# A change to a kernel

A Trainium2 kernel in raw Bass. Each change is traced through the code before it is run; then its result is given, and at the end why.

## The inputs

From the reference program:

~~~python
kernel_name = 'mk_prb_d2_jaxref_r4_de5c35'
~~~

The reference program's inputs, by name, type and shape:

~~~text
L0_attn_x: float32 [8, 512, 256]
L0_attn_Wq: float32 [256, 1024]
L0_attn_Wk: float32 [256, 1024]
L0_attn_Wv: float32 [256, 1024]
L0_attn_Wproj: float32 [1024, 256]
L0_attn_q_rms_w: float32 [64]
L0_attn_k_rms_w: float32 [64]
L0_attn_omega: float32 [16]
L0_attn_u: float32 [16, 64]
L0_ffn_gate_w: float32 [32, 256]
L0_ffn_gate_b: float32 [32]
L0_ffn_w1: float32 [32, 257, 1024]
L0_ffn_w2: float32 [32, 1025, 256]
L1_attn_W_K: float32 [256, 256]
L1_attn_W_V: float32 [256, 256]
L1_attn_W1: float32 [64, 256]
L1_attn_W2: float32 [256, 64]
L1_attn_m1: float32 [64, 256]
L1_attn_m2: float32 [256, 64]
L1_ffn_router_w: float32 [16, 256]
L1_ffn_router_b: float32 [16]
L1_ffn_w1: float32 [1024, 256]
L1_ffn_b1: float32 [1024]
L1_ffn_w2: float32 [256, 1024]
L1_ffn_b2: float32 [256]
~~~

## The kernel

This version passes the check below. Parts that the changes do not touch are left out, as marked.

~~~python
import math
from collections import namedtuple
from contextlib import ExitStack
import concourse.bass as bass
import concourse.mybir as mybir
F32 = mybir.dt.float32
F32R = mybir.dt.float32r
U32 = mybir.dt.uint32
ALU = mybir.AluOpType
ACT = mybir.ActivationFunctionType
AX = mybir.AxisListType
P = 128
# ... lines 13 to 16 left out
    def __init__(self, ctx, nc, name, per, unit=1):
        self.per, self.unit = per, unit
        self.sem = ctx.enter_context(nc.semaphore(name))
    def at(self, turn, n=None):
        n = self.per if n is None else n
        return max(turn * (self.per * self.unit) + n * self.unit, 0)
# ... lines 23 to 25 left out
        self.sem = ctx.enter_context(nc.semaphore(name))
# ... lines 27 to 31 left out
def share(nc, ctx, name, *sets):
    out, most = [], 0
    for tiles in sets:
        with ExitStack() as inner:
            out.append({n: inner.enter_context(nc.sbuf_tensor(n, shape, dt)) for n, shape, dt in tiles})
        most = max(most, sum(-(-math.prod(shape[1:]) // 8) * 8 for _, shape, _ in tiles))
    ctx.enter_context(nc.sbuf_tensor(name, [P, most], F32))
    return out
# ... lines 40 to 42 left out
def build(nc, t, out):
    x_in = t["L0_attn_x"]
    B, T, C = x_in.shape
    NT = T // P
    KC = C // P
    H, D = t["L0_attn_u"].shape
    HP = H // 2
    E = t["L0_ffn_gate_w"].shape[0]
    F = t["L0_ffn_w1"].shape[2]
    NB = t["L1_ffn_router_w"].shape[0]
    HID = t["L1_ffn_w1"].shape[0]
    HC = HID // P
    M1 = t["L1_attn_W1"].shape[0]
    TOPK = NB // 4
    GRP = P // E
    assert (B, T, C, H, D, E, F) == (8, 512, 256, 16, 64, 32, 1024) and GRP == 4
    scratch = lambda name, shape, dt=F32: nc.dram_tensor(name, shape, dt, kind="Internal").ap()
# ... lines 60 to 63 left out
    eo_d = scratch("eo_d", (E, P, C))
    with ExitStack() as whole:
        def sb_in(ctx):
            return lambda name, shape, dt=F32: ctx.enter_context(nc.sbuf_tensor(name, shape, dt))
        def banks(ctx, n, name):
            return [ctx.enter_context(nc.psum_tensor(f"{name}{i}", [P, 512], F32)) for i in range(n)]
        sb = sb_in(whole)
        ident = sb("ident", [P, P])
# ... lines 72 to 90 left out
def attention_constants(g, ctx):
    KC, HP, NT, T, C, H, D = (g[k] for k in ("KC", "HP", "NT", "T", "C", "H", "D"))
    sb = g["sb_in"](ctx)
    W = 3 * P + 2
    n = KC * HP * W
    NB, HC, M1 = g["NB"], g["HC"], g["M1"]
    wide = [P, KC, HP, W]
    first, second = share(
        g["nc"], ctx, "area_w",
        (("w_hi", wide, F32R), ("w_lo", wide, F32R)),
        (("up_hi", [P, KC, HC, P], F32R), ("up_lo", [P, KC, HC, P], F32R),
# ... lines 102 to 104 left out
         ("sp", [P, HC, P], F32), ("spread", [P, HC, P], F32R), ("shutT", [P, 2, T], F32R),
         ("m1T", [P, KC, M1], F32), ("rT", [P, KC, NB], F32), ("number", [P, NB], F32)))
# ... lines 107 to 113 stand in the diff
        wp_lo=sb("wp_lo", [P, HP, C], F32R),
# ... lines 115 to 125 left out
    KC, C, HC, M1, NB = (g[k] for k in ("KC", "C", "HC", "M1", "NB"))
    sb = g["sb_in"](ctx)
# ... lines 128 to 132 left out
def routing_tiles(g):
    NT, C, KC, E, T, H, D = (g[k] for k in ("NT", "C", "KC", "E", "T", "H", "D"))
    SLOTS = 3
    return (
# ... lines 137 to 159 left out
        ("pick", [E, 2, T], F32),
# ... lines 161 to 167 stand in the diff
        ("e0", [P, H], F32),
        ("l0", [P, H], F32),
        ("gk", [P, KC, H], F32),
        ("qk_w", [P, 2], F32))
def route_tokens(nc, t, g, ctx, tiles, bank):
    B, T, C, NT, KC, E, H, D = (g[k] for k in ("B", "T", "C", "NT", "KC", "E", "H", "D"))
    ident, merged, half = g["ident"], g["merged"], g["half"]
# ... lines 175 to 179 left out
    SLOTS = 3
    gate_in, gT_hi, gT_lo, gate_b, stats, mv, var, rstd, shift, xT_hi, xT_lo = (tiles[k] for k in (
        "gate_in", "gT_hi", "gT_lo", "gate_b", "stats", "mv", "var", "rstd", "shift", "xT_hi", "xT_lo"))
# ... lines 183 to 196 stand in the diff
    topped, nmax_done, left_done, rden_done = ev("topped", 1), ev("nmax_done", 1), ev("left_done", 1), ev("rden_done", 1)
    kept_done, pick_done, merged_done, pickT_done = (
# ... lines 199 to 210 stand in the diff
        def get(b):
            eng.dma_start(x[b % SLOTS][:, :, :], t["L0_attn_x"][b].rearrange("(n p) c -> p n c", p=P)).then_inc(load[b % SLOTS].sem, 16)
        get(0)
        eng.dma_start(gate_in[:, :], t["L0_ffn_gate_w"]).then_inc(gate_load.sem, 16)
# ... lines 215 to 226 stand in the diff
                eng.dma_start(xnT_hi_d[b], xT_hi[:, b % 2, :, :].bitcast(F32)).then_inc(store[b % 2].sem, 16)
                eng.dma_start(xnT_lo_d[b], xT_lo[:, b % 2, :, :].bitcast(F32)).then_inc(store[b % 2].sem, 16)
        def put_pick(b):
# ... lines 230 to 239 stand in the diff
        for u in range(2):
            eng.wait_ge(store[u].sem, store[u].at(B // 2 - 2))
            eng.wait_ge(store_p[u].sem, store_p[u].at(B // 2 - 1))
    def tensor(eng, early):
        eng.wait_ge(gate_load.sem, gate_load.at(0))
# ... lines 245 to 250 stand in the diff
            for k in range(KC):
# ... lines 252 to 254 left out
        def gate(b):
            x_hi, x_lo = split_of(b, c_hi, xT_hi), split_of(b, c_lo, xT_lo)
            eng.wait_ge(gate_copied.sem, gate_copied.at(0))
            eng.wait_ge(logits_done.sem, logits_done.at(b - 1))
            start = True
            for k in range(KC):
                eng.wait_ge(lo_done.sem, lo_done.at(b, k + 1))
                for w, a in ((gT_hi, x_lo), (gT_lo, x_hi), (gT_hi, x_hi)):
                    m = eng.matmul(bL[0:E, :], w[:, k, :], a[:, k, :], start=start,
                                   stop=(k == KC - 1 and w is gT_hi and a is x_hi))
                    start = False
# ... lines 266 to 297 stand in the diff
                eng.dma_start(qk_w[rows, i:i + 1], t[name].unsqueeze(1)).then_inc(qk_load.sem, 16)
# ... lines 299 to 315 left out
        def copy_logits(b):
# ... lines 317 to 320 left out
            eng.activation(logits[:, b % 2, :], bL[0:E, :], ACT.Identity, bias=gate_b[:, 0:1]).then_inc(logits_done.sem, 1)
        def exp(b):
            eng.wait_ge(nmax_done.sem, nmax_done.at(b))
            eng.wait_ge(pick_done.sem, pick_done.at(b - 1))
# ... lines 325 to 339 stand in the diff
# ... lines 340 to 342 left out
        for b in range(B):
# ... lines 344 to 356 stand in the diff
                eng.wait_ge(e_exp.sem, e_exp.at(0))
# ... lines 358 to 365 stand in the diff
            u = b % SLOTS
            eng.wait_ge(var_done.sem, var_done.at(b))
            eng.wait_ge(xn_done.sem, xn_done.at(b - SLOTS))
            eng.tensor_tensor(rstd[:, u, :], var[:, u, :], half[:, 0:NT], ALU.pow).then_inc(rstd_done.sem, 1)
            eng.tensor_scalar(mv[:, u, :, 0], mv[:, u, :, 0], -1.0, None, ALU.mult).then_inc(rstd_done.sem, 1)
# ... lines 371 to 380 stand in the diff
        for h in range(H):
            eng.memset(slope[:, h:h + 1], slopes[h]).then_inc(slopes_done.sem, 1)
        eng.wait_ge(mask_set.sem, mask_set.at(0))
        eng.affine_select(out=mask[:, T - P:T], in_=mask[:, T - P:T], compare_op=ALU.is_ge,
                          fill=NEG, base=0, pattern=[[-1, P]], channel_multiplier=1).then_inc(cleared.sem, 1)
# ... lines 386 to 400 left out
        for b in range(B):
# ... lines 402 to 408 stand in the diff
    def vector(eng, early):
        def moments(b):
            u = b % SLOTS
            eng.wait_ge(load[u].sem, load[u].at(b // SLOTS))
# ... lines 413 to 432 left out
        def weigh(b):
# ... lines 434 to 436 left out
            eng.scalar_tensor_tensor(left[:, :], left[:, :], LOWEST / 2, expd[:, :],
                                     ALU.is_le, ALU.mult).then_inc(kept_done.sem, 1)
            eng.wait_ge(rden_done.sem, rden_done.at(b))
            eng.wait_ge(kept_done.sem, kept_done.at(b))
# ... lines 441 to 471 stand in the diff
                eng.wait_ge(gk_hi.sem, gk_hi.at(k))
                eng.tensor_tensor(w_lo[:, k, :, 3 * P:], src, w_hi[:, k, :, 3 * P:].bitcast(F32), ALU.subtract).then_inc(gk_split.sem, 1)
        def finish_omega():
            eng.wait_ge(e_log.sem, e_log.at(0))
# ... lines 476 to 489 left out
        eng.tensor_tensor(gT_lo[:, :, :], grid, gT_hi[:, :, :].bitcast(F32), ALU.subtract).then_inc(gate_copied.sem, 1)
# ... lines 491 to 510 stand in the diff
# ... lines 511 to 522 left out
def attend(nc, t, out, g):
    B, T, C, NT, KC, H, D, HP, E, F, GRP = (g[k] for k in (
        "B", "T", "C", "NT", "KC", "H", "D", "HP", "E", "F", "GRP"))
    merged, eo_d = g["merged"], g["eo_d"]
    FW = F // GRP
    NF = FW // P
    NTURN = B * HP
    assert E * 2 == NTURN
    HC, M1, NB = g["HC"], g["M1"], g["NB"]
    ident = g["ident"]
# ... lines 533 to 540 left out
    with ExitStack() as ctx:
        sb = g["sb_in"](ctx)
# ... lines 543 to 546 left out
        ss = sb("ssq", [P, NT * 4])
# ... lines 548 to 551 left out
# ... lines 552 to 559 stand in the diff
# ... lines 560 to 579 left out
        area_w2 = scores["area_w2"]
# ... lines 581 to 583 left out
        eo = hidT[:, :, :].rearrange("p f q -> p (f q)")
        bank = g["banks"](ctx, 8, "at")
        bQ, bR, bS = bank[0:2], bank[2:5], bank[5:8]
        bY, bX, bH = bS
        bP = (bS, [bR[2], bR[0], bR[1]])
# ... lines 589 to 595 left out
        ev = lambda name, per, unit=1: Signal(ctx, nc, name, per, unit)
# ... lines 597 to 600 left out
        pe_q, pe_t, pe_s, pe_y, pe_o = ev("pe_q", NT), ev("pe_t", 3), ev("pe_s", 8), ev("pe_y", 1), ev("pe_o", 4)
        pe_p0, pe_p1 = ev("pe_p0", 3), ev("pe_p1", 3)
        pe_h, pe_hT, pe_eo = ev("pe_h", 1), ev("pe_hT", 1), ev("pe_eo", 1)
        raw_A, squared, r0_done, gate_exp = ev("raw_A", NT - 1), ev("squared", 1), ev("r0_done", 2), ev("gate_exp", 2)
        q_hi_done, k_hi_done, kaug_done, exp_done = ev("q_hi_done", 1), ev("k_hi_done", 1), ev("kaug_done", 1), ev("p_exp", 8)
        pt0_A, pt1_A, y_hi_done, hid_done = ev("pt0_A", 2), ev("pt1_A", 2), ev("y_hi_done", 1), ev("hid_done", 1)
# ... lines 607 to 617 left out
        prep_hi, prep_done, spread_set, prepared = ev("prep_hi", 1), ev("prep_done", 1), ev("spread_set", 5), ev("prepared", 1)
        def begins_in(s):
            return 2 * (s // 4) + s % 4 if s < NTURN and s % 4 < 2 else None
        def ends_in(s):
            return 2 * (s // 4) + s % 4 - 2 if s < NTURN and s % 4 >= 2 else None
        l2 = g["l2_weights"]
        up_hi, up_lo, downT_hi, downT_lo = (l2[k] for k in ("up_hi", "up_lo", "downT_hi", "downT_lo"))
        readT_hi, readT_lo, spread, shutT = (l2[k] for k in ("readT_hi", "readT_lo", "spread", "shutT"))
# ... lines 626 to 635 stand in the diff
                jobs.append(((up_hi[:, k, h:h + 4, :], up_lo[:, k, h:h + 4, :]), P,
# ... lines 637 to 644 left out
        wide = [n for n in range(len(jobs)) if len(jobs[n][0]) == 2]
# ... lines 646 to 659 stand in the diff
        with nc.Block() as block:
            @block.sync
            def _(eng):
# ... lines 663 to 673 left out
                def load_w2(m):
                    eng.wait_ge(pe_eo.sem, pe_eo.at(m - 1))
                    eng.dma_start(w2[:, :, :], t["L0_ffn_w2"][m, 0:F, :].rearrange("(j p) c -> p j c", p=P)).then_inc(w2_load.sem, 16)
                    eng.wait_ge(eo_done.sem, eo_done.at(m - 1))
                    eng.dma_start(bias2[0:E, :], t["L0_ffn_w2"][m, F, :].partition_broadcast(E)).then_inc(bias2_load.sem, 16)
                def store_eo(m):
                    eng.wait_ge(eo_done.sem, eo_done.at(m))
                    eng.dma_start(eo_d[m], eo).then_inc(eo_store.sem, 16)
# ... lines 682 to 690 left out
                for s in range(NTURN + 1):
# ... lines 692 to 705 left out
                    if s == NTURN - HP - 1:
                        eng.wait_ge(pe_q.sem, pe_q.at(NTURN - HP - 1))
# ... lines 708 to 710 left out
# ... lines 711 to 727 stand in the diff
# ... lines 728 to 736 left out
            def _(eng):
                def project(j, n):
                    if n == 0:
                        eng.wait_ge(xT_load[(j // HP) % 2].sem, xT_load[(j // HP) % 2].at(j // HP // 2 - 1))
                        eng.wait_ge(raw_A.sem, raw_A.at(j - 1, 2))
                    elif n == 1:
                        eng.wait_ge(raw_A.sem, raw_A.at(j - 1, 3))
                    elif n == 2:
                        eng.wait_ge(raw_D.sem, raw_D.at(j))
                    else:
                        eng.wait_ge(raw_A.sem, raw_A.at(j, 1))
                    start = True
                    for k in range(KC):
                        for a, w in ((xT_lo, w_hi), (xT_hi, w_lo), (xT_hi, w_hi)):
                            m = eng.matmul(bQ[n % 2][:, 0:W], a[:, (j // HP) % 2, k, n * P:(n + 1) * P], w[:, k, j % HP, :],
                                           start=start, stop=(k == KC - 1 and a is xT_hi and w is w_hi))
                            start = False
                    m.then_inc(pe_q.sem, 1)
# ... lines 755 to 849 left out
                def output(b, n):
# ... lines 851 to 855 left out
# ... lines 856 to 862 stand in the diff
                                           start=(h == 0 and y is yT_lo), stop=(h == HP - 1 and y is yT_hi and w is wp_hi))
                    m.then_inc(pe_o.sem, 1)
                def prepare(s, slot):
                    for n in jobs_at.get((s, slot), ()):
                        dst, width, srcs = jobs[n]
# ... lines 868 to 875 left out
                        if srcs is None:
# ... lines 877 to 885 stand in the diff
                                rows, cols = src.shape
                                m = eng.transpose(bQ[n % 2][0:cols, i * width:(i + 1) * width], src, ident[0:rows, 0:rows])
                        m.then_inc(pe_prep.sem, 1)
                def early(b, i):
# ... lines 890 to 904 stand in the diff
                project(1, 2)
# ... lines 906 to 949 left out
            def _(eng):
                def take_raw(j, n):
                    eng.wait_ge(pe_q.sem, pe_q.at(j, n + 1))
                    if n == 1:
                        eng.wait_ge(v_done.sem, v_done.at(j - 2))
                        eng.wait_ge(norm_done.sem, norm_done.at(j - 2))
                        eng.wait_ge(gate_in.sem, gate_in.at(j - 2))
                    eng.activation(raw[:, j % 2, n, :], bQ[n % 2][:, 0:W], ACT.Copy).then_inc(raw_A.sem, 1)
# ... lines 958 to 963 left out
                def rsqrt(j):
                    eng.wait_ge(ssd.sem, ssd.at(j))
                    eng.activation(lnv[:, :], ss[:, :], ACT.Ln).then_inc(r0_done.sem, 1)
                    eng.wait_ge(newton.sem, newton.at(j - 1))
                    eng.wait_ge(r0_done.sem, r0_done.at(j, 1))
                    eng.activation(r0[:, :], lnv[:, :], ACT.Exp, scale=-0.5).then_inc(r0_done.sem, 1)
                def gate(j):
                    eng.wait_ge(gate_in.sem, gate_in.at(j))
                    eng.wait_ge(gate_g.sem, gate_g.at(j - 1))
                    eng.activation(ge[:, :, :], ge[:, :, :], ACT.Exp).then_inc(gate_exp.sem, 1)
                    eng.wait_ge(gate_exp.sem, gate_exp.at(j, 1))
                    eng.activation(gp[:, :, :], ge[:, :, :], ACT.Ln, bias=1.0).then_inc(gate_exp.sem, 1)
# ... lines 976 to 1009 left out
                def prepare(s, slot):
                    for n in jobs_at.get((s, slot), ()):
                        if n in wide:
# ... lines 1013 to 1027 stand in the diff
                copy_k(0)
# ... lines 1029 to 1079 left out
            def _(eng):
                def take_raw(j):
                    eng.wait_ge(pe_q.sem, pe_q.at(j, 1))
                    eng.wait_ge(v_done.sem, v_done.at(j - 2))
                    eng.wait_ge(squared.sem, squared.at(j - 2))
                    eng.tensor_copy(raw[:, j % 2, 0, :], bQ[0][:, 0:W]).then_inc(raw_D.sem, 1)
# ... lines 1086 to 1107 left out
                def gate(j):
                    eng.wait_ge(gate_exp.sem, gate_exp.at(j))
                    eng.scalar_tensor_tensor(gl[:, :, :], gl[:, :, :], 0.0, gp[:, :, :], ALU.max, ALU.add).then_inc(gate_g.sem, 1)
# ... lines 1111 to 1175 left out
                def prepare(s, slot):
                    for n in jobs_at.get((s, slot), ()):
                        dst = jobs[n][0]
                        eng.wait_ge(pe_prep.sem, pe_prep.at(n))
                        if n in wide:
                            eng.wait_ge(prep_hi.sem, prep_hi.at(wide.index(n)))
# ... lines 1182 to 1188 stand in the diff
                def early(b, i):
                    if b == B - 1:
                        take_raw(0)
# ... lines 1192 to 1303 left out
def second_layer(nc, t, out, g):
    B, T, C, NT, KC, E, NB, HC, M1, TOPK, GRP, F = (g[k] for k in (
        "B", "T", "C", "NT", "KC", "E", "NB", "HC", "M1", "TOPK", "GRP", "F"))
    ident, half, pick_d, x1_d, eo_d, ctx = (g[k] for k in ("ident", "half", "pick_d", "x1_d", "eo_d", "ctx"))
    rb, b1, b2, rT, number, spread, shutT = (g[k] for k in ("rb", "b1", "b2", "rT", "number", "spread", "shutT"))
    back_hi, back_lo = g["back_hi"], g["back_lo"]
    up_hi, up_lo, downT_hi, downT_lo, readT_hi, readT_lo = (g[k] for k in (
        "up_hi", "up_lo", "downT_hi", "downT_lo", "readT_hi", "readT_lo"))
    xT_hi, xT_lo = g["c_hi"], g["c_lo"]
    bF, bR, bU, bD, bMem = (g[k] for k in ("bF", "bR", "bU", "bD", "bMem"))
    x1_stored, prepared = g["x1_stored"], g["prepared"]
    N = NT * C
    area = g["area_raw"]
    xr = area[:, 0:N].rearrange("p (n c) -> p n c", n=NT)
# ... lines 1318 to 1323 stand in the diff
    xn = area[:, 0:N].rearrange("p (n c) -> p n c", n=NT)
# ... lines 1325 to 1328 left out
    at = 0
# ... lines 1330 to 1339 left out
    idxf = piece(NT * 8).rearrange("p (n i) -> p n i", n=NT)
# ... lines 1341 to 1346 stand in the diff
    xT_done, mem_done, relu_done = ev("xT_done3", 2), ev("mem_done", 1), ev("relu_done", HC)
# ... lines 1348 to 1353 left out
    def get_x(eng, b):
        eng.wait_ge(x1_stored.sem, x1_stored.at(b))
        eng.dma_start(xr[:, :, :], x1_d[b].rearrange("(n p) c -> p n c", p=P)).then_inc(load.sem, load.unit)
        for j in range(GRP):
# ... lines 1358 to 1364 stand in the diff
    def sync(eng):
        def put(b):
            eng.wait_ge(out_done.sem, out_done.at(b))
            eng.dma_start(out[b].rearrange("(n p) c -> p n c", p=P), xo[:, :, :]).then_inc(store.sem, store.unit)
# ... lines 1369 to 1376 left out
# ... lines 1377 to 1387 stand in the diff
# ... lines 1388 to 1474 left out
        for b in range(B - 1):
# ... lines 1476 to 1481 stand in the diff
# ... lines 1482 to 1498 left out
        def turn(b):
            memory(b)
            relu(b, range(0, 3))
# ... lines 1502 to 1507 stand in the diff
# ... lines 1508 to 1513 left out
    def gpsimd(eng):
        for b in range(0, B):
            eng.wait_ge(var_done.sem, var_done.at(b))
# ... lines 1517 to 1522 stand in the diff
            for i in range(2):
                eng.wait_ge(pe_add.sem, pe_add.at(b, i + 1))
# ... lines 1525 to 1605 left out
        def turn(b):
# ... lines 1607 to 1611 left out
# ... lines 1612 to 1617 stand in the diff
# ... lines 1618 to 1643 left out
~~~

## The check

Each version is built for the chip and then run in the instruction-level simulator with its race detector on. The run must end, and the outputs must be finite and agree with the reference within bounds. A version can fail by a data race, a semaphore race, a deadlock, NaN or inf, wrong values, a read of memory that it has not written, or a refusal by the build. The simulator fills memory that was never written with NaN and refuses most reads of bytes that still belong to an earlier tile.

## Change 1, to the kernel above

~~~diff
--- before.py
+++ after.py
@@ -107,7 +107,8 @@
     tokens, early = share(
         g["nc"], ctx, "area_c",
         (("c_hi", [P, 2, KC, T], F32R), ("c_lo", [P, 2, KC, T], F32R)),
-        (("w1n0", [P, HC // 2, C], F32), ("between", [P, KC, T], F32), ("w1n1", [P, HC // 2, C], F32)))
+        (("w1n0", [P, HC // 2, C], F32), ("small_n", [P, KC * T], F32), ("w1n1", [P, HC // 2, C], F32),
+         ("router_n", [P, C], F32)))
     return dict(
         first, W=W, l2_weights=second,
         wp_hi=sb("wp_hi", [P, HP, C], F32R),
@@ -161,7 +162,9 @@
         ("pickT", [P, NT, E], F32),
         ("raw_w", [P, KC, 3, H * D], F32),
         ("u_in", [P, H, D], F32),
-        ("kw", [P, D], F32),
+        ("u_blk", [P, H // 2, 2], F32),
+        ("u_sq", [P, H // 2, 2], F32),
+        ("u_half", [P, H // 2], F32),
         ("ss", [P, H], F32),
         ("slope", [P, H], F32),
         ("om", [P, H], F32),
@@ -183,14 +186,17 @@
     x, xn = [tiles[f"x_in{u}"] for u in range(SLOTS)], [tiles[f"xn_{u}"] for u in range(SLOTS)]
     logits, top8, left, nmax, expd, den, rden, pick, pickT = (tiles[k] for k in (
         "logits", "top8", "left", "nmax", "expd", "den", "rden", "pick", "pickT"))
-    raw_w, u_in, kw, tmp, ss, slope, om, e0, l0, gk, qk_w, qaug32 = (tiles[k] for k in (
-        "raw_w", "u_in", "kw", "tmp", "ss", "slope", "om", "e0", "l0", "gk", "qk_w", "qaug32"))
+    raw_w, u_in, u_blk, u_sq, u_half, tmp, ss, slope, om, e0, l0, gk, qk_w, qaug32 = (tiles[k] for k in (
+        "raw_w", "u_in", "u_blk", "u_sq", "u_half", "tmp", "ss", "slope", "om", "e0", "l0", "gk", "qk_w", "qaug32"))
+    per = H // 2
+    wkT = [tile[:, i * per:(i + 1) * per, :].rearrange("p h d -> p (h d)") for tile in (tmp, u_in) for i in range(2)]
+    u8, ones = wkT[3][0:per, 0:P], wkT[3][:, P:2 * P]
     bT, bL, bP, bM = (bank[2:4], bank[4:6]), bank[6], bank[7][:, 0:P], bank[7][:, P:]
     ev = lambda name, per, unit=1: Signal(ctx, nc, "r_" + name, per, unit)
     gate_load, gate_t, gate_copied = ev("gate_load", 2, 16), ev("gate_t", 1), ev("gate_copied", 2)
     load = [ev(f"load{u}", 1, 16) for u in range(SLOTS)]
     store, store_p = [ev(f"store{u}", 2, 16) for u in range(2)], [ev(f"store_p{u}", 1, 16) for u in range(2)]
-    u_load, qk_load, w_load = ev("u_load", 3, 16), ev("qk_load", 4, 16), ev("w_load", 3, 16)
+    u_load, qk_load, k_load, w_load = ev("u_load", 2, 16), ev("qk_load", 4, 16), ev("k_load", 1, 16), ev("w_load", 2, 16)
     stat, agg, var_done = ev("stat", NT), ev("agg", NT), ev("var_done", 1)
     rstd_done, shift_done = ev("rstd_done", 2), ev("shift_done", 1)
     xn_done, hi_done, lo_done = ev("xn_done", NT), ev("hi_done", KC), ev("lo_done", KC)
@@ -199,12 +205,16 @@
         ev("kept_done", 1), ev("pick_done", 1), ev("merged_done", 1), ev("pickT_done", 1))
     pe_xT, pe_gate, pe_pickT, pe_merged = ev("pe_xT", KC), ev("pe_gate", 1), ev("pe_pickT", 1), ev("pe_merged", 1)
     logits_done, exp_done, w_hi_done, w_lo_done = ev("logits_done", 1), ev("exp_done", 1), ev("w_hi_done", 1), ev("w_lo_done", 1)
-    u_sq, u_ss, u_kw, u_max, e_in, e_exp, e_log = (
-        ev(n, 1) for n in ("u_sq", "u_ss", "u_kw", "u_max", "e_in", "e_exp", "e_log"))
-    u_rs, slopes_done, mask_set, small, gk_mul, gk_sum = (
-        ev("u_rs", 1), ev("slopes_done", H), ev("mask_set", 1), ev("small", 5), ev("gk_mul", 1), ev("gk_sum", 1))
+    pe_key, u_placed, wk_copied, u_max, e_in, e_exp, e_log = (
+        ev("pe_key", 7), ev("u_placed", 6), ev("wk_copied", 1), ev("u_max", 1), ev("e_in", 1), ev("e_exp", 1), ev("e_log", 1))
+    turned_u, turned_wk, summed_u, keys_done = 1, (2, 4, 5, 6), 3, 7
+    u_rs, slopes_done, mask_set, u_cleared = ev("u_rs", 1), ev("slopes_done", H), ev("mask_set", 1), ev("u_cleared", 3)
     gk_done, gk_hi, aug_set, tail = ev("gk_done", 1), ev("gk_hi", 1), ev("aug_set", 6), ev("tail", 1)
     gk_split, ready, cleared = ev("gk_split", 1), ev("ready", 3), ev("cleared", 5)
+    def pickT_of(b):
+        return tmp[:, 0:NT * E // D, :].rearrange("p h d -> p (h d)").rearrange("p (n e) -> p n e", n=NT) if b == B - 1 else pickT
+    def bank_of(b):
+        return bL if b == B - 1 else bM
     def split_of(b, tile, ring):
         return tile[:, b, :, :] if b < 2 else ring[:, b % 2, :, :]
     def sync(eng):
@@ -215,12 +225,12 @@
         eng.dma_start(gate_b[:, :], t["L0_ffn_gate_b"].unsqueeze(1)).then_inc(gate_load.sem, 16)
         get(1)
         get(2)
-        for dst, src in ((u_in[:, :, :], t["L0_attn_u"].partition_broadcast(P)),
-                         (kw[:, :], t["L0_attn_k_rms_w"].partition_broadcast(P)),
-                         (om[:, :], t["L0_attn_omega"].partition_broadcast(P))):
-            eng.dma_start(dst, src).then_inc(u_load.sem, 16)
-        for i, name in enumerate(("L0_attn_Wq", "L0_attn_Wk", "L0_attn_Wv")):
-            eng.dma_start(raw_w[:, :, i, :], t[name].rearrange("(k p) n -> p k n", p=P)).then_inc(w_load.sem, 16)
+        eng.wait_ge(u_cleared.sem, u_cleared.at(0))
+        eng.dma_start(u8, t["L0_attn_u"].rearrange("(j n) d -> j (n d)", n=2)).then_inc(u_load.sem, 16)
+        eng.dma_start(om[:, :], t["L0_attn_omega"].partition_broadcast(P)).then_inc(u_load.sem, 16)
+        def get_w(i, name, done):
+            eng.dma_start(raw_w[:, :, i, :], t[name].rearrange("(k p) n -> p k n", p=P)).then_inc(done.sem, 16)
+        get_w(1, "L0_attn_Wk", k_load)
         def put(b):
             eng.wait_ge(lo_done.sem, lo_done.at(b))
             if b >= 2:
@@ -230,10 +240,14 @@
             eng.wait_ge(pick_done.sem, pick_done.at(b))
             eng.dma_start(pick_d[b], pick[:, b % 2, :]).then_inc(store_p[b % 2].sem, 16)
         for b in range(B):
-            put(b)
+            if b > 0:
+                put(b)
             if b + 3 < B:
                 eng.wait_ge(xn_done.sem, xn_done.at(b))
                 get(b + 3)
+            if b == 0:
+                get_w(0, "L0_attn_Wq", w_load)
+                get_w(2, "L0_attn_Wv", w_load)
             if b > 0:
                 put_pick(b - 1)
         put_pick(B - 1)
@@ -245,6 +259,31 @@
         for k in range(KC):
             m = eng.transpose(bP[:, k * E:(k + 1) * E], gate_in[:, k * P:(k + 1) * P], ident[0:E, 0:E])
         m.then_inc(gate_t.sem, 1)
+        def turn_u():
+            eng.wait_ge(u_load.sem, u_load.at(0))
+            eng.transpose(bank[0][:, 0:per], u8, ident[0:per, 0:per]).then_inc(pe_key.sem, 1)
+        def sum_u():
+            eng.wait_ge(u_cleared.sem, u_cleared.at(0))
+            eng.wait_ge(u_placed.sem, u_placed.at(0))
+            eng.matmul(bank[1][:, 0:H], ones, u_sq[:, :, :].rearrange("p j n -> p (j n)"), start=True, stop=True).then_inc(pe_key.sem, 1)
+        def turn_wk(r):
+            eng.wait_ge(k_load.sem, k_load.at(0))
+            if r == 1:
+                eng.wait_ge(u_max.sem, u_max.at(0))
+            eng.wait_ge(wk_copied.sem, wk_copied.at(r - 2))
+            for j in range(2):
+                for k in range(KC):
+                    m = eng.transpose(bank[r % 2][:, (j * KC + k) * P:(j * KC + k + 1) * P],
+                                      raw_w[:, k, 1, (2 * r + j) * P:(2 * r + j + 1) * P], ident[:, :])
+            m.then_inc(pe_key.sem, 1)
+        def gate_keys():
+            eng.wait_ge(wk_copied.sem, wk_copied.at(3))
+            for k in range(KC):
+                for j in range(per):
+                    at = (j % 2 * KC + k) * P
+                    m = eng.matmul(bank[0][:, k * H + 2 * j:k * H + 2 * j + 2], wkT[j // 2][:, at:at + P], u_blk[:, j, :],
+                                   start=True, stop=True)
+            m.then_inc(pe_key.sem, 1)
         def turn_x(b):
             eng.wait_ge(lo_done.sem, lo_done.at(b - 2))
             eng.wait_ge(xn_done.sem, xn_done.at(b))
@@ -266,32 +305,44 @@
             m.then_inc(pe_gate.sem, 1)
         def turn_pick(b):
             eng.wait_ge(pick_done.sem, pick_done.at(b))
-            eng.wait_ge(merged_done.sem, merged_done.at(b - 1))
+            eng.wait_ge(merged_done.sem, merged_done.at(b - 1 if b < B - 1 else b - 2))
             eng.wait_ge(pickT_done.sem, pickT_done.at(b - 1))
             for n in range(NT):
                 m = eng.transpose(bP[:, n * E:(n + 1) * E], pick[:, b % 2, n * P:(n + 1) * P], ident[0:E, 0:E])
             m.then_inc(pe_pickT.sem, 1)
         def merge(b):
-            eng.wait_ge(pickT_done.sem, pickT_done.at(b))
-            eng.wait_ge(merged_done.sem, merged_done.at(b - 1))
+            if b < B - 2:
+                eng.wait_ge(pickT_done.sem, pickT_done.at(b))
+                eng.wait_ge(merged_done.sem, merged_done.at(b - 1))
+            else:
+                eng.wait_ge(pickT_done.sem, pickT_done.at(B - 1))
+                eng.wait_ge(logits_done.sem, logits_done.at(B - 1))
             for k in range(KC):
                 for n in range(NT):
-                    m = eng.matmul(bM[:, k * E:(k + 1) * E], xn[b % SLOTS][:, n, k * P:(k + 1) * P], pickT[:, n, :],
+                    m = eng.matmul(bank_of(b)[:, k * E:(k + 1) * E], xn[b % SLOTS][:, n, k * P:(k + 1) * P], pickT_of(b)[:, n, :],
                                    start=(n == 0), stop=(n == NT - 1))
             m.then_inc(pe_merged.sem, 1)
         turn_x(0)
         gate(0)
         turn_x(1)
+        turn_u()
         for b in range(B):
+            if 0 < b <= 4:
+                turn_wk(b - 1)
+            if b == 5:
+                gate_keys()
             if b + 1 < B:
                 gate(b + 1)
+            if b == 1:
+                sum_u()
             early(b, 0)
             turn_pick(b)
             early(b, 1)
             if b + 2 < B:
                 turn_x(b + 2)
-            merge(b)
-            early(b, 2)
+                merge(b)
+        merge(B - 2)
+        merge(B - 1)
     def scalar(eng, early):
         for rows in (slice(0, D), slice(D, P)):
             for i, name in enumerate(("L0_attn_q_rms_w", "L0_attn_k_rms_w")):
@@ -325,15 +376,24 @@
             eng.activation(expd[:, :], logits[:, b % 2, :], ACT.Exp, bias=nmax[:, 0:1],
                            accum_out=den[:, 0:1]).then_inc(exp_done.sem, 1)
         def copy_pick(b):
-            eng.wait_ge(pe_merged.sem, pe_merged.at(b - 1))
+            if b < B - 1:
+                eng.wait_ge(pe_merged.sem, pe_merged.at(b - 1))
+            else:
+                eng.wait_ge(pe_key.sem, pe_key.at(0, keys_done))
             eng.wait_ge(pe_pickT.sem, pe_pickT.at(b))
-            eng.activation(pickT[:, :, :], bP[:, 0:NT * E].rearrange("p (n e) -> p n e", n=NT), ACT.Copy).then_inc(pickT_done.sem, 1)
+            eng.activation(pickT_of(b)[:, :, :], bP[:, 0:NT * E].rearrange("p (n e) -> p n e", n=NT), ACT.Copy).then_inc(pickT_done.sem, 1)
         def copy_merged(b):
             eng.wait_ge(pe_merged.sem, pe_merged.at(b))
             eng.activation(merged[:, :, :, b],
-                           bM[:, 0:KC * E].rearrange("p (k e) -> p k e", k=KC), ACT.Copy).then_inc(merged_done.sem, 1)
+                           bank_of(b)[:, 0:KC * E].rearrange("p (k e) -> p k e", k=KC), ACT.Copy).then_inc(merged_done.sem, 1)
+        def copy_wk(r):
+            eng.wait_ge(pe_key.sem, pe_key.at(0, turned_wk[r]))
+            eng.activation(wkT[r], bank[r % 2][:, :], ACT.Copy).then_inc(wk_copied.sem, 1)
         def split_weights(i, k):
-            eng.wait_ge(w_load.sem, w_load.at(0))
+            if i == 1:
+                eng.wait_ge(k_load.sem, k_load.at(0))
+            else:
+                eng.wait_ge(w_load.sem, w_load.at(0))
             eng.activation(w_hi[:, k, :, i * P:(i + 1) * P],
                            raw_w[:, k, i, :].rearrange("p (h n) -> p h n", n=P), ACT.Copy).then_inc(w_hi_done.sem, 1)
         norm(0)
@@ -344,13 +404,15 @@
             if b + 1 < B:
                 split_high(b + 1)
             exp(b)
-            if b > 0:
+            if 0 < b < B - 1:
                 copy_merged(b - 1)
+            if 0 < b <= 4:
+                copy_wk(b - 1)
             early(b, 0)
             if b + 2 < B:
                 norm(b + 2)
             if b < 6:
-                split_weights(b // 2, b % 2)
+                split_weights((1, 0, 2)[b // 2], b % 2)
             if b == 6:
                 eng.wait_ge(e_in.sem, e_in.at(0))
                 eng.activation(e0[:, :], e0[:, :], ACT.Exp).then_inc(e_exp.sem, 1)
@@ -358,8 +420,11 @@
                 eng.activation(l0[:, :], e0[:, :], ACT.Ln, bias=1.0).then_inc(e_log.sem, 1)
             if b + 1 < B:
                 copy_logits(b + 1)
+            early(b, 1)
             copy_pick(b)
-            early(b, 1)
+        early(B - 1, 2)
+        copy_merged(B - 2)
+        early(B - 1, 3)
         copy_merged(B - 1)
     def gpsimd(eng):
         def power(b):
@@ -371,10 +436,13 @@
             eng.wait_ge(rstd_done.sem, rstd_done.at(b))
             eng.tensor_tensor(shift[:, u, :], mv[:, u, :, 0], rstd[:, u, :], ALU.mult).then_inc(shift_done.sem, 1)
         def split_weights(i, k):
-            eng.wait_ge(w_hi_done.sem, w_hi_done.at(2 * i + k))
+            eng.wait_ge(w_hi_done.sem, w_hi_done.at(2 * (1, 0, 2).index(i) + k))
             eng.tensor_tensor(w_lo[:, k, :, i * P:(i + 1) * P],
                               raw_w[:, k, i, :].rearrange("p (h n) -> p h n", n=P),
                               w_hi[:, k, :, i * P:(i + 1) * P].bitcast(F32), ALU.subtract).then_inc(w_lo_done.sem, 1)
+        eng.memset(u_blk[:, :, :], 0.0).then_inc(u_cleared.sem, 1)
+        eng.memset(u_sq[:, :, :], 0.0).then_inc(u_cleared.sem, 1)
+        eng.memset(ones, 1.0).then_inc(u_cleared.sem, 1)
         eng.memset(mask[:, :], 0.0).then_inc(mask_set.sem, 1)
         eng.iota(pos[:, :], pattern=[[P, NT]], base=-(T // 2), channel_multiplier=1,
                  allow_small_or_imprecise_dtypes=True)
@@ -402,7 +470,7 @@
             if b + 3 < B:
                 power(b + 3)
             if b < 6:
-                split_weights(b // 2, b % 2)
+                split_weights((1, 0, 2)[b // 2], b % 2)
             if b == 2:
                 eng.wait_ge(u_max.sem, u_max.at(0))
                 eng.tensor_tensor(ss[:, :], ss[:, :], half[:, 0:H], ALU.pow).then_inc(u_rs.sem, 1)
@@ -441,31 +509,29 @@
             eng.wait_ge(pe_pickT.sem, pe_pickT.at(b - 2))
             eng.wait_ge(store_p[b % 2].sem, store_p[b % 2].at(b // 2 - 1))
             eng.tensor_scalar(pick[:, b % 2, :], left[:, :], rden[:, 0:1], None, ALU.mult).then_inc(pick_done.sem, 1)
-        def square_u():
+        def place_u():
             eng.wait_ge(u_load.sem, u_load.at(0))
-            eng.tensor_tensor(tmp[:, :, :], u_in[:, :, :], u_in[:, :, :], ALU.mult).then_inc(u_sq.sem, 1)
             eng.scalar_tensor_tensor(e0[:, :], om[:, :], -1.0, om[:, :], ALU.mult, ALU.min).then_inc(e_in.sem, 1)
-            eng.wait_ge(u_sq.sem, u_sq.at(0))
-            eng.tensor_reduce(ss[:, :], tmp[:, :, :], AX.X, ALU.add).then_inc(u_ss.sem, 1)
-        def scale_u():
-            eng.tensor_tensor(u_in[:, :, :], u_in[:, :, :],
-                              kw[:, :].unsqueeze(1).to_broadcast([P, H, D]), ALU.mult).then_inc(u_kw.sem, 1)
-            eng.wait_ge(u_ss.sem, u_ss.at(0))
-            eng.tensor_scalar(ss[:, :], ss[:, :], 1e-12, None, ALU.max).then_inc(u_max.sem, 1)
-        def gate_keys(k):
-            eng.wait_ge(w_load.sem, w_load.at(0))
-            eng.wait_ge(u_kw.sem, u_kw.at(0))
-            eng.wait_ge(gk_sum.sem, gk_sum.at(k - 1))
-            eng.tensor_tensor(tmp[:, :, :], raw_w[:, k, 1, :].rearrange("p (h d) -> p h d", h=H),
-                              u_in[:, :, :], ALU.mult).then_inc(gk_mul.sem, 1)
-            eng.wait_ge(gk_mul.sem, gk_mul.at(k))
-            eng.tensor_reduce(gk[:, k, :], tmp[:, :, :], AX.X, ALU.add).then_inc(gk_sum.sem, 1)
+            eng.wait_ge(u_cleared.sem, u_cleared.at(0))
+            eng.wait_ge(qk_load.sem, qk_load.at(0))
+            eng.wait_ge(pe_key.sem, pe_key.at(0, turned_u))
+            for n in range(2):
+                rows = slice(n * D, (n + 1) * D)
+                eng.tensor_scalar(u_blk[rows, :, n], bank[0][rows, 0:per], qk_w[rows, 1:2], None, ALU.mult).then_inc(u_placed.sem, 1)
+                eng.tensor_copy(u_half[rows, :], bank[0][rows, 0:per]).then_inc(u_placed.sem, 1)
+            eng.wait_ge(u_placed.sem, u_placed.at(0, 4))
+            for n in range(2):
+                rows = slice(n * D, (n + 1) * D)
+                eng.tensor_tensor(u_sq[rows, :, n], u_half[rows, :], u_half[rows, :], ALU.mult).then_inc(u_placed.sem, 1)
+        def bound_u():
+            eng.wait_ge(pe_key.sem, pe_key.at(0, summed_u))
+            eng.tensor_scalar(ss[:, :], bank[1][:, 0:H], 1e-12, None, ALU.max).then_inc(u_max.sem, 1)
         def finish_gate_keys():
             eng.wait_ge(u_rs.sem, u_rs.at(0))
+            eng.wait_ge(pe_key.sem, pe_key.at(0, keys_done))
             for k in range(KC):
                 src = gk[:, k, :].rearrange("p (h n) -> p h n", n=2)
-                eng.wait_ge(gk_sum.sem, gk_sum.at(k))
-                eng.scalar_tensor_tensor(gk[:, k, :], gk[:, k, :], float(D) ** -0.5, ss[:, :], ALU.mult,
+                eng.scalar_tensor_tensor(gk[:, k, :], bank[0][:, k * H:(k + 1) * H], float(D) ** -0.5, ss[:, :], ALU.mult,
                                          ALU.mult).then_inc(gk_done.sem, 1)
                 eng.wait_ge(gk_done.sem, gk_done.at(k))
                 eng.tensor_copy(w_hi[:, k, :, 3 * P:], src).then_inc(gk_hi.sem, 1)
@@ -491,20 +557,19 @@
         moments(1)
         split_low(0)
         moments(2)
-        square_u()
         for b in range(B):
+            early(b, 0)
             choose(b)
             if b + 1 < B:
                 split_low(b + 1)
-            early(b, 0)
             weigh(b)
             if b + 3 < B:
                 moments(b + 3)
             if b == 0:
-                scale_u()
-            if b in (1, 2):
-                gate_keys(b - 1)
-            if b == 4:
+                place_u()
+            if b == 1:
+                bound_u()
+            if b == 6:
                 finish_gate_keys()
             if b == 6:
                 finish_omega()
@@ -552,8 +617,10 @@
         qkn = sq
         slope32 = sb("slope32", [P, NT, 2])
         shift32 = sb("shift32", [P, NT, 2])
-        qT_hi, qT_lo = sb("qT_hi", [P, T], F32R), sb("qT_lo", [P, T], F32R)
-        kT_hi, kT_lo = sb("kT_hi", [P, T], F32R), sb("kT_lo", [P, T], F32R)
+        turned, added = share(
+            nc, ctx, "area_q", tuple((n, [P, T], F32R) for n in ("qT_hi", "qT_lo", "kT_hi", "kT_lo")),
+            (("eo4", [P, GRP, C], F32), ("pick_s", [P, T], F32R), ("eo_s", [P, C], F32R)))
+        qT_hi, qT_lo, kT_hi, kT_lo = (turned[n] for n in ("qT_hi", "qT_lo", "kT_hi", "kT_lo"))
         routed, scores, hidden, early = share(
             nc, ctx, "area_p", routing_tiles(g),
             tuple((f"prob{u}{h}", [P, off[NT]], F32) for u in range(2) for h in range(2)) + (
@@ -626,10 +693,11 @@
         sp, m1T, rT, number = (l2[k] for k in ("sp", "m1T", "rT", "number"))
         w1n = [g["w1n0"], g["w1n1"]]
         w2n = area_w1[:, :].rearrange("p (k f) -> p k f", k=KC)
-        wk = area_w2[:, 0:KC * C].rearrange("p (k c) -> p k c", k=KC)
-        m2n = area_w2[:, KC * C:KC * (C + 2 * M1)].rearrange("p (k m) -> p k m", k=KC)
+        small_n = g["small_n"]
+        wk = small_n[:, 0:KC * C].rearrange("p (k c) -> p k c", k=KC)
+        m2n = small_n[:, KC * C:KC * (C + 2 * M1)].rearrange("p (k m) -> p k m", k=KC)
         at = KC * (C + 2 * M1)
-        m1n, rn = area_w2[0:M1, at:at + C], area_w2[0:NB, at + C:at + 2 * C]
+        m1n, rn = small_n[0:M1, at:at + C], g["router_n"][0:NB, :]
         jobs = []
         for k in range(KC):
             for h in range(0, HC, 4):
@@ -646,14 +714,14 @@
         def filled(n):
             dst, width, srcs = jobs[n]
             rows, cols = dst[0].shape[0], width * len(srcs or (0,) * KC)
-            view = bQ[n % 2][0:rows, 0:cols]
+            view = (bR[2] if srcs is None else bQ[n % 2])[0:rows, 0:cols]
             if srcs is None:
                 return view.rearrange("p (k m) -> p k m", k=KC).unsqueeze(2).to_broadcast([P, KC, 2, M1])
             return view.rearrange("p (a b) -> p a b", b=dst[0].shape[2]) if len(dst[0].shape) == 3 else view
         jobs_at = {(NTURN - 2 + n // 4, n % 4): (n,) for n in range(8)}
-        jobs_at.update({(NTURN, 0): (8, 9), (NTURN, 1): (10, 11)})
+        jobs_at.update({(NTURN, 2): (8, 9, 10, 11)})
         second = second_layer(nc, t, out, dict(
-            g, ctx=ctx, back_hi=l2["back_hi"], back_lo=l2["back_lo"], up_hi=up_hi, up_lo=up_lo, downT_hi=downT_hi, downT_lo=downT_lo, readT_hi=readT_hi, readT_lo=readT_lo,
+            g, ctx=ctx, added=added, back_hi=l2["back_hi"], back_lo=l2["back_lo"], up_hi=up_hi, up_lo=up_lo, downT_hi=downT_hi, downT_lo=downT_lo, readT_hi=readT_hi, readT_lo=readT_lo,
             spread=spread, shutT=shutT, rT=rT, number=number, area_raw=area_raw, area_sq=area_sq, hidden=hidden,
             hT=hidden["hT"], area_w1=area_w1, area_w2=area_w2, bF=bS[1:3], bR=bS[0], bU=bQ, bD=bR[0:2], bMem=bR[2],
             x1_stored=xr_store, prepared=prepared))
@@ -711,17 +779,16 @@
                     if s == NTURN - 2:
                         eng.wait_ge(pe_h.sem, pe_h.at(E - 1))
                         eng.dma_start(w2n[:, :, :], t["L1_ffn_w2"].rearrange("(k p) f -> p k f", p=P)).then_inc(w2n_load.sem, 16)
-                    if ends_in(s) is not None:
-                        store_eo(ends_in(s))
-                        if ends_in(s) + 1 < E:
-                            load_w2(ends_in(s) + 1)
-                    if s == NTURN - 1:
-                        eng.wait_ge(pe_eo.sem, pe_eo.at(E - 1))
+                        eng.wait_ge(pe_q.sem, pe_q.at(NTURN - 1))
                         for dst, src in ((rn, t["L1_ffn_router_w"]), (m1n, t["L1_attn_W1"]),
                                          (m2n[:, :, 0:M1], t["L1_attn_W2"].rearrange("(k p) m -> p k m", p=P)),
                                          (m2n[:, :, M1:2 * M1], t["L1_attn_W2"].rearrange("(k p) m -> p k m", p=P)),
                                          (wk[:, :, :], t["L1_attn_W_K"].rearrange("(k p) c -> p k c", p=P))):
                             eng.dma_start(dst, src).then_inc(small_load.sem, 16)
+                    if ends_in(s) is not None:
+                        store_eo(ends_in(s))
+                        if ends_in(s) + 1 < E:
+                            load_w2(ends_in(s) + 1)
                     if s > 0 and s % HP == 0:
                         if s == NTURN:
                             eng.wait_ge(eo_store.sem, eo_store.at(E - 1))
@@ -856,7 +923,7 @@
                     elif b < B - 1:
                         eng.wait_ge(raw_A.sem, raw_A.at(b * HP + HP + 2, n + 2))
                     else:
-                        eng.wait_ge(prep_done.sem, prep_done.at(len(jobs) - 1))
+                        eng.wait_ge(prep_done.sem, prep_done.at(len(jobs) - 2))
                     for h in range(HP):
                         for y, w in ((yT_lo, wp_hi), (yT_hi, wp_lo), (yT_hi, wp_hi)):
                             m = eng.matmul(bQ[n % 2][:, 0:C], y[:, h, n * P:(n + 1) * P], w[:, h, :],
@@ -877,9 +944,10 @@
                             eng.wait_ge(prep_done.sem, prep_done.at(n - 1))
                         eng.wait_ge(prep_done.sem, prep_done.at(n - 2))
                         if srcs is None:
+                            eng.wait_ge(pt1_A.sem, pt1_A.at(NTURN - 1))
                             for k in range(KC):
                                 for kk in range(KC):
-                                    m = eng.matmul(bQ[n % 2][:, k * M1:(k + 1) * M1], wk[:, kk, k * P:(k + 1) * P],
+                                    m = eng.matmul(bR[2][:, k * M1:(k + 1) * M1], wk[:, kk, k * P:(k + 1) * P],
                                                    m1T[:, kk, :], start=(kk == 0), stop=(kk == KC - 1))
                         else:
                             for i, src in enumerate(srcs):
@@ -890,15 +958,14 @@
                     if (b, i) == (B - 2, 0):
                         route.weights_ready(eng)
                         project(0, 0)
+                        project(0, 1)
                     if (b, i) == (B - 2, 1):
-                        project(0, 1)
-                    if (b, i) == (B - 2, 2):
                         project(0, 2)
+                        project(0, 3)
                     if (b, i) == (B - 1, 1):
-                        project(0, 3)
+                        project(1, 0)
+                        project(1, 1)
                 route.tensor(eng, early)
-                project(1, 0)
-                project(1, 1)
                 turn_q(0)
                 turn_k(0)
                 turn_aug(0)
@@ -1013,15 +1080,17 @@
                             eng.wait_ge(pe_prep.sem, pe_prep.at(n))
                             eng.activation(jobs[n][0][0], filled(n), ACT.Copy).then_inc(prep_hi.sem, 1)
                 def early(b, i):
+                    if (b, i) == (B - 2, 1):
+                        take_raw(0, 1)
                     if (b, i) == (B - 1, 0):
-                        take_raw(0, 1)
                         take_raw(0, 2)
-                    if (b, i) == (B - 1, 1):
                         take_raw(0, 3)
                         square(0)
+                    if (b, i) == (B - 1, 2):
+                        rsqrt(0)
+                    if (b, i) == (B - 1, 3):
+                        gate(0)
                 route.scalar(eng, early)
-                rsqrt(0)
-                gate(0)
                 take_raw(1, 1)
                 route.over(eng)
                 copy_q(0)
@@ -1182,7 +1251,7 @@
                             eng.tensor_tensor(dst[1], filled(n), dst[0].bitcast(F32), ALU.subtract).then_inc(prep_done.sem, 1)
                         else:
                             eng.tensor_copy(dst[0], filled(n)).then_inc(prep_done.sem, 1)
-                    if (s, slot) == (NTURN, 1):
+                    if (s, slot) == (NTURN, 2):
                         eng.wait_ge(prep_done.sem, prep_done.at(len(jobs) - 1))
                         eng.wait_ge(spread_set.sem, spread_set.at(0))
                         eng.tensor_copy(spread[:, :, :], sp[:, :, :]).then_inc(prepared.sem, 1)
@@ -1318,6 +1387,8 @@
     xo = area[:, N:2 * N].rearrange("p (n c) -> p n c", n=NT)
     pick4 = area[:, 2 * N:2 * N + T]
     eo = area[:, 2 * N + T:2 * N + T + C]
+    eo4, pick_s, eo_s = (g["added"][k] for k in ("eo4", "pick_s", "eo_s"))
+    WHOLE = 2
     area = g["area_w1"]
     x1 = area[:, :].rearrange("p (u n c) -> p u n c", u=2, n=NT)
     area = g["area_w2"]
@@ -1341,6 +1412,7 @@
     eq = piece(NT * NB * TOPK).rearrange("p (n i k) -> p n i k", n=NT, i=NB)
     shut = piece(NT * NB).rearrange("p (n i) -> p n i", n=NT)
     ev = lambda name, per, unit=1: Signal(ctx, nc, name, per, unit)
+    pick_hi, eo_sum, eo_hi, eo_split = ev("pick_hi", 1), ev("eo_sum", 1), ev("eo_hi", 1), ev("eo_split", 3)
     load, store = ev("load3", 2 * GRP + 1, 16), ev("store3", 1, 16)
     pe_add, pe_xT, pe_r, pe_shut = ev("pe_add", 2), ev("pe_xT3", 2), ev("pe_r", 1), ev("pe_shut", 1)
     pe_mem, pe_up, pe_down = ev("pe_mem", 1), ev("pe_up", HC), ev("pe_down", 2)
@@ -1358,7 +1430,10 @@
             eng.dma_start(pick4[j * E:(j + 1) * E, :], pick_d[b]).then_inc(load.sem, load.unit)
     def get_eo(eng, b):
         for j in range(GRP):
-            eng.dma_start(eo[j * E:(j + 1) * E, :], eo_d[:, j * E + b, :]).then_inc(load.sem, load.unit)
+            if b < WHOLE:
+                eng.dma_start(eo[j * E:(j + 1) * E, :], eo_d[:, j * E + b, :]).then_inc(load.sem, load.unit)
+            else:
+                eng.dma_start(eo4[j * E:(j + 1) * E, :, :], eo_d.rearrange("e (j i) c -> i e j c", j=GRP)[b]).then_inc(load.sem, load.unit)
     def free(eng, b):
         eng.wait_ge(pe_add.sem, pe_add.at(b))
         eng.wait_ge(x1_done.sem, x1_done.at(b))
@@ -1377,11 +1452,15 @@
         eng.wait_ge(store.sem, store.at(B - 1))
     def tensor(eng, output):
         def add(b):
-            eng.wait_ge(load.sem, load.at(b))
+            if b < WHOLE:
+                eng.wait_ge(load.sem, load.at(b))
+            else:
+                eng.wait_ge(eo_split.sem, eo_split.at(b - WHOLE))
             eng.wait_ge(lo_done.sem, lo_done.at(b - 1))
             eng.wait_ge(shutT_done.sem, shutT_done.at(b - 1))
+            rows, sums = (pick4, eo) if b < WHOLE else (pick_s, eo_s)
             for n in range(NT):
-                m = eng.matmul(bF[n // 2][:, (n % 2) * C:(n % 2 + 1) * C], pick4[:, n * P:(n + 1) * P], eo[:, :],
+                m = eng.matmul(bF[n // 2][:, (n % 2) * C:(n % 2 + 1) * C], rows[:, n * P:(n + 1) * P], sums[:, :],
                                start=True, stop=True)
                 if n % 2:
                     m.then_inc(pe_add.sem, pe_add.unit)
@@ -1476,6 +1555,10 @@
             turn(b)
         last(B - 1)
     def scalar(eng):
+        def high_pick(b):
+            eng.wait_ge(load.sem, load.at(b))
+            eng.wait_ge(pe_add.sem, pe_add.at(b - 1))
+            eng.activation(pick_s[:, :], pick4[:, :], ACT.Copy).then_inc(pick_hi.sem, pick_hi.unit)
         def copy_x(b):
             eng.wait_ge(hi_done.sem, hi_done.at(b - 1))
             eng.wait_ge(lo_done.sem, lo_done.at(b - 1))
@@ -1502,6 +1585,8 @@
             memory_high(b)
             copy_x(b + 1)
             relu(b, range(3, HC))
+            if b + 2 < B:
+                high_pick(b + 2)
         def last(b):
             memory(b)
             relu(b, range(0, 3))
@@ -1517,6 +1602,19 @@
             eng.wait_ge(xn_done.sem, xn_done.at(b - 1))
             eng.tensor_tensor(rstd[:, :], var[:, :], half[:, 0:NT], ALU.pow).then_inc(rstd_done.sem, rstd_done.unit)
     def vector(eng, output):
+        def split_eo(b):
+            eng.wait_ge(load.sem, load.at(b))
+            eng.wait_ge(pe_add.sem, pe_add.at(b - 1))
+            eng.tensor_reduce(eo[:, :], eo4[:, :, :].rearrange("p j c -> p c j"), AX.X, ALU.add).then_inc(eo_sum.sem, eo_sum.unit)
+            eng.wait_ge(eo_sum.sem, eo_sum.at(b - WHOLE))
+            eng.tensor_copy(eo_s[:, :], eo[:, :]).then_inc(eo_hi.sem, eo_hi.unit)
+            eng.wait_ge(eo_hi.sem, eo_hi.at(b - WHOLE))
+            for j in (1, 3):
+                rows = slice(j * E, (j + 1) * E)
+                eng.tensor_tensor(eo_s[rows, :], eo[rows, :], eo_s[rows, :].bitcast(F32), ALU.subtract).then_inc(eo_split.sem, eo_split.unit)
+            eng.wait_ge(pick_hi.sem, pick_hi.at(b - WHOLE))
+            eng.tensor_tensor(pick_s[2 * E:P, :], pick4[2 * E:P, :], pick_s[2 * E:P, :].bitcast(F32), ALU.subtract).then_inc(
+                eo_split.sem, eo_split.unit)
         def norm(b):
             eng.wait_ge(load.sem, load.at(b))
             eng.wait_ge(out_done.sem, out_done.at(b - 2))
@@ -1612,6 +1710,8 @@
             choose(b + 1)
             relu_low(b, range(6, HC))
             copy_shut(b + 1)
+            if b + 2 < B:
+                split_eo(b + 2)
             add_b2(b)
             finish(b)
         def last(b):
~~~

### Trace

1. Hunks in order.
- area_c's second set becomes w1n0, small_n, w1n1, router_n.
- Routing tiles lose kw and gain u_blk, u_sq, u_half.
- route_tokens adds wkT views over tmp and u_in, and u8 and ones inside wkT[3]. Semaphores pe_key, u_placed, wk_copied, u_cleared and k_load are new, with pickT_of and bank_of.
- sync: u as [8, 128], Wk first, Wq and Wv later.
- tensor: turn_u, sum_u, turn_wk, gate_keys on bank[0] and bank[1]; merges 6 and 7 delayed.
- scalar: copy_wk, pick copy into tmp for the last batch, split order (1, 0, 2).
- gpsimd: three memsets, split index.
- vector: place_u, bound_u, finish_gate_keys at b=6, early moved.
- attend: area_q is shared with eo4, pick_s, eo_s; preparation jobs 8 to 11 move to slot 2, with job 11 on bR[2]; small loads at NTURN-2; early work moved.
- second_layer: summed and split eo/pick from b=2, with pick_hi, eo_sum, eo_hi, eo_split.

2. pe_key counts. `turn_u()` before the loop gives 1. At b=1, `turn_wk(0)` gives 2 and `sum_u()` gives 3. At b=2, 3, 4, turn_wk(1), (2), (3) give 4, 5, 6. At b=5 `gate_keys()` gives 7. `turned_u, turned_wk, summed_u, keys_done = 1, (2, 4, 5, 6), 3, 7` agrees, and `at(0, n)` is n.

3. The aliased staging. u8 is rows 0:8, columns 0:128 of wkT[3]; ones is columns 128:256. They are rewritten by copy_wk(3), which waits pe_key >= 6. TensorE has by then completed turn_u (1) and sum_u (3), so both old reads are ended. The memset of ones is before the PE read through `u_cleared.at(0)` = 3. u_blk and u_sq are cleared in full before place_u writes their halves, which also waits 3.

4. Who guards bank[0]? Writers among the new key work: turn_u (columns 0:8), turn_wk(0) (all 512 columns), turn_wk(2), gate_keys. The first readers are in place_u on VectorE: `bank[0][rows, 0:per]`, four instructions, placed after `moments(b + 3)` in vector turn b=0.
turn_wk(0) waits `k_load.at(0)` = 16. `if r == 1` does not apply. `wk_copied.at(r - 2)` is at(-2) = max(-2 + 1, 0) = 0. So its own waits name nothing from place_u. Does an earlier TensorE wait cover it?

5. TensorE before turn_wk(0), by hand: the gate_in transposes, turn_x(0), gate(0), turn_x(1), turn_u, then in b=0 gate(1), early(0,0) which does nothing, turn_pick(0), early(0,1) which does nothing, turn_x(2), merge(0). Their printed waits are logits_done(0), lo_done(1), pick_done(0), lo_done(0), xn_done(2), pickT_done(0).
On VectorE, lo_done(1) is from split_low(1) and pick_done(0) from weigh(0). Both stand before moments(3) and place_u. pickT_done(0) is from ScalarE's copy_pick(0), which waits pe_pickT(0). Ahead of it are exp(0), norm(2), split_weights(1, 0) and copy_logits(1), for batches whose vector work (moments(2), split_low(1)) also stands before place_u. The u_placed waits printed are in sum_u and in place_u itself. sum_u comes after turn_wk(0) and gate(2) in turn b=1, so its wait is too late for this write.

6. Could the unseen lines of turn_x, norm and copy_logits close it? They belong to unchanged code, which cannot name u_placed. An indirect order would need a vector increment that follows place_u; the next such work is choose(1), which none of batches 0 to 2's transposes, norm(2), or logits(1) needs. The load order also leaves the window open: moments(3) waits `load[0].at(1)` = 32, and sync issues get(3) only after xn_done(0), behind the Wk DMA that releases turn_wk(0).

7. The effect. ACT/DVE/PE run separate streams, and the Trainium skill's PSUM page says a TensorE write beside a VectorE read of one bank and quadrant is a collision, with software required to order them. Here the write covers columns 0:8 too, so the transposed u may also be replaced by Wk columns before place_u copies it. This is an unordered write after read on bank[0], and a bank conflict as well.

8. Bank[1] for contrast. sum_u writes columns 0:16, bound_u reads them and raises u_max, and turn_wk(1) waits `u_max.at(0)`. Later, turn_wk(2) waits wk_copied.at(0) = 1, turn_wk(3) waits 2, and gate_keys waits wk_copied.at(3) = 4. Those reuses are ordered; only r=0 has an empty guard.

9. Does anything stop the run before b=1? The u DMA waits only three gpsimd memsets at the head of that stream. turn_u waits 32 on u_load, which two DMAs give. place_u waits pe_key 1 and qk_load 64, issued at the head of scalar. sum_u's u_placed total is 4 + 2 = 6, matching its per. No cycle there. The new ops here are legal: each row slice in place_u starts at 0 or 64, and at most one tensor input is in PSUM (qk_w is a pointer scalar).

10. Later places. The split order: index of 1, 0, 2 gives w_hi_done counts 1..6 in the scalar order. Batch 7's pickT in tmp is written after pe_key 7, when gate_keys has read wkT[0]. Scalar copies merged 0..5 in the loop, then 6 and 7; TensorE's turn_pick(7) waits merged_done(5), reachable. merge(6) writes bM after merged_done(5), and merge(7) writes bL after logits_done(7).

11. Early projections. project(0,2) at (6,1) waits raw_D 1, given at vector's early(7,0), which follows finish_gate_keys and needs no later PE work. project(0,3) waits raw_A 1 from scalar early(6,1), ahead of copy_pick(6). No cycle shows.

12. Second layer. eo4 (1024), pick_s (512), eo_s (256) total 1792 columns within area_q's 2048. For group rows 0 to 3 the products are hi·hi, hi·lo, lo·hi, lo·lo, so the sum keeps its value. eo_split gets 2 + 1 = 3. The sync order of the loads is left out; nothing printed there fails before route_tokens does.

13. Weighing. The bank[0] reuse by turn_wk(0) is unordered with place_u on every schedule and is met in the first routing turns. Wrong key gates could follow from the clobber, but the detector should see the race first. Forecast: a data race on PSUM bank[0], between TensorE's Wk transposes and VectorE's reads of transposed u.

Verdict before the run: it fails with a data race (chance of passing: 7 in 100).

### Result

The version failed with a data race.

~~~text
PsumBankConflict: PSUM bank conflict (core 0): PE WRITE(at0) and the earlier DVE READ(at0) both use PSUM bank 0, partitions 0-31, and nothing orders them: the earlier instruction is DVE instruction #51 and engine PE is only synchronized with DVE instructions through #39.
Prior Instruction I-17808 : DVE TensorCopy out=[dt.float32@u_half_set:[[8, 64], [1, 8]]] in=[dt.float32@at0_set:[[512, 64], [1, 8]]]  update:S[r_u_placed]++1
Current Instruction I-816 :  PE Matmult wait:S[r_wk_copied]>=0 out=[dt.float32@at0_set:[[512, 128], [1, 128]]] in=[dt.float32@ident_set:[[128, 128], [1, 128]], dt.float32@raw_w_set+1024:[[6144, 128], [1, 128]]] start_tensor_calc=True stop_tensor_calc=True is_transpose=True tile_size=(128, 128) tile_position=(0, 0) 
~~~

## Trying a fix

Steps 4 and 5 found this. DVE #51 is `place_u`'s TensorCopy from `at0` into `u_half`; the PE Matmult is `turn_wk(0)`, whose `r_wk_copied` wait is for 0. PE knows DVE only through #39. `turn_wk(0)` needs `u_placed` 4, covering all four reads.

~~~diff
--- before.py
+++ after.py
@@ -269,4 +269,6 @@
         def turn_wk(r):
             eng.wait_ge(k_load.sem, k_load.at(0))
+            if r == 0:
+                eng.wait_ge(u_placed.sem, u_placed.at(0, 4))
             if r == 1:
                 eng.wait_ge(u_max.sem, u_max.at(0))
~~~

The first four `u_placed` increments come from the only bank[0] readers in `place_u`. Increments 5 and 6 follow VectorE's own wait for 4, so a wait for 4 is sound. `place_u` needs only `turn_u`, loads and memsets from outside its stream, all independent of `turn_wk(0)`, so no cycle appears. The other bank reuses carry waits. The remaining risk is a second fault in the moved early work, the shared areas or the second layer, where many lines are left out. Chance of passing: 77 in 100.

The patched version passed the check.

The run confirms that a wait for 4 on `u_placed` ends the conflict and leaves the check nothing else to report; the patched version was not run on a chip. It cures the fault. All four reads of `bank[0]` are covered, the squares are not waited for, and the change is kept whole. It gives up the overlap of `turn_wk(0)` with those reads, and the TensorE work queued after `turn_wk(0)` waits with it.

## Why change 1 failed

No engine may write a quadrant of a PSUM bank that another engine still reads unless something, such as a wait, direct or through other waits, orders the two; the message applies that rule to bank 0, partitions 0-31. The Trainium skill's PSUM page adds that such a meeting in one bank and quadrant raises `PSUM_COLLISION` and mostly spoils the read. On a chip the read would mostly return wrong data if they overlap, and an earlier write would replace u outright (not run). Before the change the printed gate-key work ran on the Vector engine from `raw_w`, `u_in` and `tmp`, with no PSUM bank in it.

The trace in hindsight. The forecast was right, and steps 4 to 6 decided it. Step 5's list of waits leaves out some, such as `u_load`, but none of those orders `place_u`. Step 6 rested on left-out lines of `turn_x`, `norm` and `copy_logits`; the message settles that doubt, since it gives how far PE was synchronized with DVE. Step 8's closure of the `bank[1]` reuse fits the patched version, which adds no wait there. The doubts of steps 9 to 12 are settled for the simulator by that version's pass, and not for a chip.

To carry over. When new work reuses a PSUM bank across engines in a rotation guarded by the count of an earlier turn, here `at(r - 2)`, evaluate the guard for the first turns: where it clamps to 0 and another engine used the bank before, find a direct or indirect wait that covers that use.
